# A change to a kernel

A Trainium2 kernel in raw Bass. Each change is traced through the code before it is run; then its result is given, and at the end why.

## The inputs

From the reference program:

~~~python
kernel_name = 'mk_vit_tower_d2_tok_img768_r4_58d432'
~~~

The reference program's inputs, by name, type and shape:

~~~text
x: float32 [64, 3, 224, 224]
L0_tok_W: float32 [192, 768]
L0_tok_b: float32 [192]
L0_attn_ln_w: float32 [192]
L0_attn_w_comp: float32 [192, 128]
L0_attn_w_qkv: float32 [128, 576]
L0_attn_w_reso: float32 [128, 48]
L0_attn_qn_w: float32 [16]
L0_attn_kn_w: float32 [16]
L0_attn_w_outgate: float32 [128, 192]
L0_attn_head_decay: float32 [12]
L0_attn_temperature: float32 [1]
L0_attn_w_proj: float32 [192, 192]
L0_attn_memn_w: float32 [192]
L0_attn_ffn_ln_w: float32 [192]
L0_attn_w1: float32 [192, 512]
L0_attn_w2: float32 [192, 512]
L0_attn_w3: float32 [512, 192]
L0_ffn_ln1_g: float32 [192]
L0_ffn_ln1_b: float32 [192]
L0_ffn_W1: float32 [768, 192]
L0_ffn_b1: float32 [768]
L0_ffn_ln2_g: float32 [768]
L0_ffn_ln2_b: float32 [768]
L0_ffn_W2: float32 [192, 768]
L0_ffn_b2: float32 [192]
L0_ffn_sparsity: float32 []
L1_attn_Wq: float32 [192, 192]
L1_attn_bq: float32 [192]
L1_attn_Wk: float32 [192, 192]
L1_attn_bk: float32 [192]
L1_attn_Wv: float32 [192, 192]
L1_attn_bv: float32 [192]
L1_attn_Wout: float32 [192, 192]
L1_attn_bout: float32 [192]
L1_ffn_w1: float32 [768, 192]
L1_ffn_b1: float32 [768]
L1_ffn_alpha_w1: float32 [768]
L1_ffn_alpha_a1: float32 [192]
L1_ffn_w2: float32 [192, 768]
L1_ffn_b2: float32 [192]
L1_ffn_alpha_w2: float32 [192]
L1_ffn_alpha_a2: float32 [768]
~~~

## The kernel

This version passes the check below. Parts that the changes do not touch are left out, as marked.

~~~python
from contextlib import ExitStack
import numpy as np
import concourse.bass as bass
from concourse import mybir
F32 = mybir.dt.float32
BF16 = mybir.dt.bfloat16
I32 = mybir.dt.int32
ALU = mybir.AluOpType
ACT = mybir.ActivationFunctionType
X = mybir.AxisListType.X
IMAGES, CHANNELS, SIDE, GRID = 64, 3, 224, 14
PATCH = SIDE // GRID
TOKENS = GRID * GRID
D = 192
KT = 2
KP = D // KT
PIX = CHANNELS * PATCH * PATCH
PIX_T = PIX // 128
H, DH = 12, 16
# ... lines 20 to 23 left out
HID = 768
HJ = HID // 128
HG = H // 4
EPS_LN, EPS_RMS = 1e-5, 1e-6
ROUND = 1.5 * 2.0 ** 23
QN, QP = -8.0, 7.0
# ... lines 30 to 37 left out
def reuse(eng, done, n, bufs=2):
    if isinstance(n, int) and n <= bufs:
        return
    eng.wait_ge(done, n - bufs)
def landed(n, buf, dmas=1):
    return (n + (1 - buf)) * (8 * dmas)
class Steps:
    def __init__(self, sem):
        self.sem, self.count = sem, 0
    def begin(self, eng):
        eng.sem_clear(self.sem)
        self.count = 0
    def mark(self, ins):
        self.count += 1
        ins.then_inc(self.sem, 1)
    def wait(self, eng):
        eng.wait_ge(self.sem, self.count)
    def link(self, eng, ins):
        self.mark(ins)
        self.wait(eng)
# ... lines 58 to 101 left out
def build(nc, t, out, phases=4):
# ... lines 103 to 107 left out
    with ctx:
        bank = [psum(f"bank{i}") for i in range(8)]
# ... lines 110 to 112 left out
        stored = [[sem(f"residual_{p}_stored_{i}") for i in range(2)] for p in "ABCD"]
# ... lines 114 to 119 left out
        if phases > 3:
            with nc.cleanup_on_exit():
                phase_c(nc, t, dst[1], out, bank, sem, stored[1], stored[3])
# ... lines 123 to 140 left out
def phase_a(nc, t, dst, bank, sem, stored, quant):
    with ExitStack() as ctx:
        def sb(name, shape, dt=F32):
            return ctx.enter_context(nc.sbuf_tensor("a_" + name, shape, dt))
        def s(name):
            return sem("a_" + name)
# ... lines 147 to 226 left out
        h_new = sb("h_new", [FC, 2, C, D])
        def two_chunks(b):
            return b[:, 0:2 * D].rearrange("p (c d) -> p c d", c=C)
        tok_p, wp_p, down_p = two_chunks(bank[0]), two_chunks(bank[0]), two_chunks(bank[6])
# ... lines 231 to 234 left out
        xt_p = bank[1][:KP, 0:KT * N2].rearrange("p (k n) -> p k n", k=KT)
# ... lines 236 to 246 left out
        xt_done = s("xn_transposed")
        xt_copied = s("xn_t_ready")
# ... lines 249 to 254 left out
        scaled = s("qk_scales")
# ... lines 256 to 271 left out
        pv_done = s("attention_summed")
        o_ready = s("attention_normed")
# ... lines 274 to 291 left out
        down_done = s("down_done")
        hn_ready = s("h_new_ready")
# ... lines 294 to 328 left out
        def _(sp):
# ... lines 330 to 333 left out
            def body(s0, s1, s2, s3, s4):
# ... lines 335 to 356 left out
                if s4:
                    n, p = s4
                    sp.wait_ge(hn_ready, n)
                    sp.dma_start(flat_out[n - 1], h_new[:, p]).then_inc(stored[p], 16)
            unrolled(FLATS, 5, body)
            for p in range(2):
                sp.wait_ge(stored[p], 16 * of_parity(FLATS, p))
        @block.tensor
        def _(pe):
# ... lines 366 to 405 left out
            def body(s0, s1, s2, s3, early):
                if s0:
                    n, p = s0
                    pe.wait_ge(pixels_in[p], landed(n, p, 3))
# ... lines 410 to 422 left out
                if s1:
                    n, p = s1
                    pe.wait_ge(xt_copied, n)
# ... lines 426 to 470 left out
                if s2:
                    by_token(s2[0], 0)
                    by_token(s2[0], 1).then_inc(pv_done, 1)
# ... lines 474 to 477 left out
                if s2:
                    n, p = s2
                    pe.wait_ge(o_ready, n)
                    transpose4(xt_p, o).then_inc(ot_done, 1)
# ... lines 482 to 495 left out
                if s0:
                    n, p = s0
                    pe.wait_ge(xn_ready, n * 2)
                    transpose4(xt_p, xn).then_inc(xt_done, 1)
# ... lines 500 to 516 left out
                if s3:
# ... lines 518 to 523 left out
                    last.then_inc(down_done, 1)
                if s2:
                    n, p = s2
                    pe.wait_ge(xf_ready, n)
                    if s0:
                        pe.wait_ge(xt_copied, s0[0])
                    transpose4(xt_p, xf).then_inc(xft_done, 1)
# ... lines 531 to 533 left out
        def _(act):
            act.wait_ge(constants, 16 * len(loads))
            nc.scalar.activation(decay[:, 1, :], decay[:, 0, :], ACT.Exp, scale=-1.0).then_inc(prep_a, 1)
# ... lines 537 to 550 left out
            def copy_sums(n, c):
                act.wait_ge(sums_done, (n - 1) * 2 + c + 1)
                nc.scalar.copy(sums_t[:, c, :], sums_p[c]).then_inc(sums_copied, 1)
            def body(s0, s1, s2, s3):
                if s1:
                    n, p = s1
                    act.wait_ge(lat_done, n)
                    nc.scalar.activation(lat_tanh[:], lat_p, ACT.Tanh, scale=0.5).then_inc(lat_tanhed, 1)
# ... lines 559 to 575 left out
                if s2:
                    n, p = s2
                    act.wait_ge(o_ready, n)
# ... lines 579 to 581 left out
                if s2:
                    act.wait_ge(ot_done, s2[0])
                    nc.scalar.copy(o_t[:], xt_p).then_inc(ot_copied, 1)
                if s3:
                    tanh_up(s3[0], 2)
                if s1:
                    n, p = s1
                    for c in range(C):
                        act.wait_ge(rope_ready, (n - 1) * 2 + c + 1)
                        nc.scalar.activation(qk_e[:, c], qk_x[:, c], ACT.Exp, bias=minus_one[:, 0:1]).then_inc(exp_ready, 1)
                if s3:
                    tanh_up(s3[0], 3)
                if s1:
                    n, p = s1
                    act.wait_ge(marked, n)
                    for c in range(C):
                        act.wait_ge(qkf_ready, (n - 1) * 2 + c + 1)
                        for part in range(2):
                            f = qk_f[:, p, c, part * H:part * H + H, :]
                            last = nc.scalar.activation(f[:, :, DH:2 * DH], f[:, :, 0:DH], ACT.Copy,
                                                        scale=marks[:, p, part, c:c + 1])
# ... lines 603 to 609 left out
                if s0:
                    n, p = s0
                    act.wait_ge(xt_done, n)
                    nc.scalar.copy(xn_t[:], xt_p).then_inc(xt_copied, 1)
# ... lines 614 to 630 left out
                if s2:
                    act.wait_ge(xft_done, s2[0])
                    nc.scalar.copy(xf_t[:], xt_p).then_inc(xft_copied, 1)
            pipeline(act, FLATS, 4, body)
        @block.gpsimd
        def _(pool):
            ts, tt = nc.gpsimd.tensor_scalar, nc.gpsimd.tensor_tensor
            def body(s0, s1, s2, s3):
# ... lines 639 to 659 left out
                G = [gate[:, i, :] for i in range(10)]
# ... lines 661 to 699 left out
                if s1:
# ... lines 701 to 703 left out
                    tt(G[7], G[6], G[0], ALU.mult).then_inc(amp_ready, 1)
# ... lines 705 to 730 left out
        def _(dve):
            ts, tt, stt = nc.vector.tensor_scalar, nc.vector.tensor_tensor, nc.vector.scalar_tensor_tensor
            done = [0]
            def prep(ins):
                done[0] += 1
                ins.then_inc(prep_v, 1)
                dve.wait_ge(prep_v, done[0])
# ... lines 738 to 742 left out
            nc.vector.reciprocal(exp_v, exp_v).then_inc(prep_d, 1)
# ... lines 744 to 799 left out
            def norm_x(n, p, c):
                dve.wait_ge(ln_scaled, n)
                ts(xn[:, c, :], h[:, p, c, :], mv[:, p, c, 0:1], r_both[:, p, c:c + 1],
                   ALU.subtract, ALU.mult).then_inc(xn_ready, 1)
            def body(s0, s1, s2, s3, early):
# ... lines 805 to 813 left out
                if s0:
# ... lines 815 to 817 left out
                    tt(h[:, p], tok_p, b_tok[:].unsqueeze(1).broadcast_to([FC, C, D]), ALU.add).then_inc(h_ready, 1)
# ... lines 819 to 831 left out
                if s2:
                    n, p = s2
                    dve.wait_ge(mask_ready, n * 2)
                    for c in range(C):
                        for j in range(4):
                            dve.wait_ge(st_done, (n - 1) * 8 + c * 4 + j + 1)
                            tt(scores[:, c, j * HG:(j + 1) * HG, :],
                               bank[4 + j][:, 0:HG * FC].rearrange("p (g n) -> p g n", g=HG),
                               mask[:, p, c, :].unsqueeze(1).broadcast_to([FC, HG, FC]), ALU.mult).then_inc(st_masked, 1)
# ... lines 841 to 850 left out
                if s1:
                    n, p = s1
                    dve.wait_ge(rows_loaded[p], landed(n, p, 4))
# ... lines 854 to 863 left out
                    r, half = qk_r[:, 0, :], qk_r[:, 1, :]
# ... lines 865 to 902 left out
                if s2:
                    n, p = s2
                    dve.wait_ge(pv_done, n)
# ... lines 906 to 914 left out
                    last.then_inc(o_ready, 1)
# ... lines 916 to 950 left out
                if s3:
                    n, p = s3
                    dve.wait_ge(down_done, n)
                    dve.wait_ge(hx_ready, n)
                    if not (isinstance(n, int) and n <= 2):
                        dve.wait_ge(stored[p], landed(n - 2, p))
                    tt(h_new[:, p], down_p, h_x1[:, p], ALU.add).then_inc(hn_ready, 1)
            pipeline_in_two(dve, FLATS, 4, SEARCHED + 3, body)
def phase_b(nc, t, src, dst, bank, sem, arrived, stored, quant):
    with ExitStack() as ctx:
        def sb(name, shape, dt=F32):
            return ctx.enter_context(nc.sbuf_tensor("b_" + name, shape, dt))
        def s(name):
            return sem("b_" + name)
        HALF = HID // 2
# ... lines 966 to 982 left out
        scale = sb("scale", [128, 2])
# ... lines 984 to 997 left out
        h_new = sb("h_new", [128, 2, D])
        yt_p = bank[0][:KP, 0:KT * 128].rearrange("p (k n) -> p k n", k=KT)
        up_p = [bank[1][:, 0:HALF], bank[2][:, 0:HALF]]
        gt_p = [bank[3][:, 0:3 * 128], bank[4][:, 0:3 * 128]]
        down_p = bank[5][:, 0:D]
# ... lines 1003 to 1018 left out
        yt_copied = s("y_t_ready")
        up_done = s("up_done")
        z_ready = s("z_ready")
        gelu_ready = s("gelu_ready")
# ... lines 1023 to 1029 left out
        down_done = s("down_done")
        hn_ready = s("h_new_ready")
# ... lines 1032 to 1046 left out
        def _(sp):
# ... lines 1048 to 1052 left out
            def body(s0, s1, s2, s3, s4):
# ... lines 1054 to 1058 left out
                if s4:
                    n, p = s4
                    sp.wait_ge(hn_ready, n)
                    sp.dma_start(dst_t[n - 1], h_new[:, p]).then_inc(stored[p], 16)
            pipeline(sp, TILES, 5, body)
            for p in range(2):
                sp.wait_ge(stored[p], 8 * TILES)
        @block.tensor
        def _(pe):
            pe.wait_ge(counts_done, 1)
            pe.matmul(bank[0][:, 0:4], quant.ones[:], per[:], start=True, stop=True).then_inc(summed, 1)
# ... lines 1070 to 1078 left out
            def up(n, p, half):
                if not (isinstance(n, int) and n == 1):
                    pe.wait_ge(z_ready, (n - 1) * 2)
                for k in range(KT):
                    last = pe.matmul(up_p[half], y_t[:, p, k, :], w1[:, k, half * HALF:(half + 1) * HALF],
                                     start=(k == 0), stop=(k == KT - 1))
                last.then_inc(up_done, 1)
            def body(s0, s1, s2, s3):
                if s2:
                    pe.wait_ge(yt_copied, s2[0])
# ... lines 1089 to 1106 left out
                if s3:
# ... lines 1108 to 1113 left out
                    last.then_inc(down_done, 1)
            pipeline(pe, TILES, 4, body)
        @block.scalar
        def _(act):
            def gelus(n, p, half):
                act.wait_ge(z_ready, (n - 1) * 2 + half + 1)
                hs = slice(half * HALF, (half + 1) * HALF)
                nc.scalar.activation(gelu[:, p, hs], z[:, hs], ACT.Gelu_apprx_tanh).then_inc(gelu_ready, 1)
            def body(s0, s1, s2, s3):
# ... lines 1123 to 1126 left out
                if s3:
# ... lines 1128 to 1130 left out
                    nc.scalar.copy(g_t[:, 0:3, :].rearrange("p j n -> p (j n)"), gt_p[0]).then_inc(gta_copied, 1)
                if s2:
                    gelus(*s2, 1)
                if s1:
                    n, p = s1
                    act.wait_ge(yt_done, n)
                    if not (isinstance(n, int) and n <= 2):
                        act.wait_ge(up_done, (n - 2) * 2)
                    nc.scalar.copy(y_t[:, p], yt_p).then_inc(yt_copied, 1)
            pipeline(act, TILES, 4, body)
        @block.gpsimd
        def _(pool):
# ... lines 1143 to 1149 left out
            def body(s0, s1, s2, s3):
# ... lines 1151 to 1169 left out
                if s1:
                    n, p = s1
                    reuse(pool, hn_ready, n)
                    pool.wait_ge(h_loaded[p], landed(n, p))
# ... lines 1174 to 1176 left out
        def _(dve):
            ts, tt, stt = nc.vector.tensor_scalar, nc.vector.tensor_tensor, nc.vector.scalar_tensor_tensor
            prep_v.begin(dve)
            def prep(ins):
                prep_v.link(dve, ins)
# ... lines 1182 to 1227 left out
            def bias(n, half):
                hs = slice(half * HALF, (half + 1) * HALF)
                dve.wait_ge(up_done, (n - 1) * 2 + half + 1)
                tt(z[:, hs], up_p[half], b1[:, hs], ALU.add).then_inc(z_ready, 1)
            def body(s0, s1, s2, s3):
# ... lines 1233 to 1238 left out
                if s1:
                    n, p = s1
                    dve.wait_ge(r_ready, n)
                    ts(y[:, p], h_in[:, p], mv[:, p, 0:1], r[:, p, 3:4], ALU.subtract, ALU.mult).then_inc(y_ready, 1)
                if s2:
# ... lines 1244 to 1246 left out
                    for half in range(2):
                        hs = slice(half * HALF, (half + 1) * HALF)
                        dve.wait_ge(gelu_ready, (n - 1) * 2 + half + 1)
                        last = nc.vector.bn_stats(stats2[:, half, :], gelu[:, p, hs])
                    middle_v.link(dve, last)
                    nc.vector.bn_aggr(mv2[:, p, :], stats2[:].rearrange("p a b -> p (a b)")).then_inc(mv2_ready, 1)
                if s0:
                    n, p = s0
                    front_v.begin(dve)
                    dve.wait_ge(h_loaded[p], landed(n, p))
                    front_v.link(dve, nc.vector.bn_stats(stats[:], h_in[:, p]))
                    nc.vector.bn_aggr(mv[:, p, :], stats[:]).then_inc(mv_ready, 1)
                if s3:
                    n, p = s3
                    dve.wait_ge(down_done, n)
                    dve.wait_ge(hb_ready, n)
                    if not (isinstance(n, int) and n <= 2):
                        dve.wait_ge(stored[p], landed(n - 2, p))
                    tt(h_new[:, p], down_p, h_b2[:, p], ALU.add).then_inc(hn_ready, 1)
                if s2:
                    n, p = s2
                    dve.wait_ge(r2_ready, n)
                    ts(gn[:, p], gelu[:, p], mv2[:, p, 0:1], r2[:, p], ALU.subtract, ALU.mult).then_inc(gn_ready, 1)
            pipeline(dve, TILES, 4, body)
def phase_c(nc, t, src, dst, bank, sem, arrived, stored):
    with ExitStack() as ctx:
        def sb(name, shape, dt=F32):
            return ctx.enter_context(nc.sbuf_tensor("c_" + name, shape, dt))
        def s(name):
            return sem("c_" + name)
        S = IMAGES
# ... lines 1278 to 1304 left out
        inv = sb("inv", [128, H])
# ... lines 1306 to 1308 left out
        h_mid = sb("h_mid", [128, 2, 2, D])
        ident_h = sb("ident_h", [128, 128], BF16)
        w1 = sb("w1", [KP, KT, HID])
        w2 = sb("w2", [128, HJ, D])
        alpha_w1 = sb("alpha_w1", [KP, HID])
        alpha_w2 = sb("alpha_w2", [128, D])
# ... lines 1315 to 1319 left out
        q2 = sb("q2", [128, HJ, D], BF16)
        cols = sb("cols", [128, 2, HJ])
        b2 = sb("b2", [128, D])
        means = sb("means", [128, 4])
        levels = sb("levels", [128, 3])
        inv_a1 = sb("inv_a1", [128, 2])
        f_stats = sb("f_stats", [128, 2, 6])
        f_mv = sb("f_mv", [128, 2, 2, 2])
        f_r = sb("f_r", [128, 2, 2])
        f_y = sb("f_y", [128, 2, D])
        xq = sb("xq", [128, 2, D], BF16)
        xq_t = sb("xq_t", [KP, KT, N2], BF16)
        g = sb("g", [128, 2, HJ, N2])
        hq = sb("hq", [128, 2, HJ, N2], BF16)
        f_hb = sb("f_hb", [128, 2, 2, D])
        o = sb("o", [128, 2, D])
        h_new = sb("h_new", [128, 2, 2, D])
        at_p = bank[3][:KP, 256:256 + KT * 128].rearrange("p (k n) -> p k n", k=KT)
# ... lines 1338 to 1346 stand in the diff
        constants = s("constants_loaded")
        f_constants = s("ffn_constants_loaded")
        prepped = s("prepared")
# ... lines 1350 to 1352 left out
        front_v = Steps(s("ln_steps_on_vector"))
        mv_ready = s("ln_stats")
        steps_p = Steps(s("ln_steps_on_gpsimd"))
# ... lines 1356 to 1358 left out
        yt_copied = s("y_t_ready")
# ... lines 1360 to 1362 left out
        q_ready = s("q_ready")
        k_ready = s("k_ready")
# ... lines 1365 to 1367 left out
        diff_ready = s("scores_less_maxima")
# ... lines 1369 to 1371 left out
        pv_done = s("attention_summed")
        inv_ready = s("sums_inverted")
        a_ready = s("attention_normed")
        at_done = s("attention_transposed")
# ... lines 1376 to 1378 left out
        mid_ready = s("h_between_ready")
        prep_v = Steps(s("ffn_prepare_on_vector"))
        prep_p = Steps(s("ffn_prepare_on_gpsimd"))
        inverted = s("ffn_scales_inverted")
        f_prepped = s("ffn_prepared_on_vector")
# ... lines 1384 to 1389 stand in the diff
        xt_done = s("xq_transposed")
# ... lines 1391 to 1397 stand in the diff
        down_done = s("down_done")
        o_ready = s("down_scaled")
        hn_ready = s("h_new_ready")
# ... lines 1401 to 1405 left out
        f_loads = [
            (w1[:], t["l1_w1"]), (w2[:], t["l1_w2"]),
            (alpha_w1[:], t["alpha_w1"].partition_broadcast(KP)),
            (alpha_w2[:], t["alpha_w2"].partition_broadcast(128)),
# ... lines 1410 to 1424 left out
        def _(sp):
# ... lines 1426 to 1430 left out
            def body(*d):
                for i in range(2):
                    s0, s1, s2, s3, s4 = tiles(d, i)
                    if s0:
# ... lines 1435 to 1438 left out
                        if isinstance(n, int) and n == 2:
# ... lines 1440 to 1447 left out
                if d[5]:
                    n, p = d[5]
                    sp.wait_ge(hn_ready, n)
                    for c in range(2):
                        for b in range(B):
                            sp.dma_start(rows_of(dst, 2 * n - 1 + c, b), h_new[64 * b:64 * b + 64, p, c])\
                                .then_inc(stored[p], 16)
            pipeline(sp, COUPLES, 6, body)
            for p in range(2):
                sp.wait_ge(stored[p], 64 * of_parity(COUPLES, p))
        @block.tensor
        def _(pe):
# ... lines 1460 to 1475 left out
            def up(two):
                for j in (2 * two, 2 * two + 1):
                    for k in range(KT):
                        last = pe.matmul(up_p[two][:, j % 2 * N2:(j % 2 + 1) * N2], q1[:, k, j * 128:(j + 1) * 128],
                                         xq_t[:, k, :], start=(k == 0), stop=(k == KT - 1))
                last.then_inc(up_done, 1)
            def body(*d):
                for i in range(2):
                    s0, s1, s2, s3, s4 = tiles(d, i)
                    if s2:
                        n, p = s2
                        pe.wait_ge(q_ready, n)
                        pe.wait_ge(k_ready, n)
# ... lines 1489 to 1495 stand in the diff
                                    cols_ = slice(64 * b, 64 * b + 64)
                                    last = pe.matmul(bank[4 + j][cols_, g_ * S:(g_ + 1) * S], q_t[rws, p, g_, cols_],
                                                     k_t[rws, p, g_, cols_], start=True, stop=True)
                            last.then_inc(s_done, 1)
                    if s4:
                        n, p = s4
                        pe.wait_ge(a_ready, n)
                        if s2 or s3:
                            pe.wait_ge(v_ready, (s2 or s3)[0])
# ... lines 1505 to 1526 stand in the diff
                        pe.wait_ge(at_copied, n)
                        for k in range(KT):
# ... lines 1529 to 1542 stand in the diff
                    if s3:
                        n, p = s3
# ... lines 1545 to 1552 stand in the diff
                                last = pe.transpose(pt_p[half][:, j * 128:(j + 1) * 128],
# ... lines 1554 to 1590 stand in the diff
                        for b in range(B):
                            for pair in range(PAIRS):
                                last = pe.matmul(o_p[64 * b:64 * b + 64, pair * 34:(pair + 1) * 34],
                                                 p_t[:, pair, 64 * b:64 * b + 64],
                                                 v[:, p, b, pair].rearrange("p a b -> p (a b)"),
# ... lines 1596 to 1610 stand in the diff
                    if s4:
# ... lines 1612 to 1624 stand in the diff
                        if not (isinstance(n, int) and n <= 2):
                            act.wait_ge(s_done, (n - 2) * 4)
                        for g_ in range(HG):
# ... lines 1628 to 1635 stand in the diff
                        if not (isinstance(n, int) and n <= 2):
                            act.wait_ge(pt_done, (n - 2) * 2)
                        nc.scalar.activation(probs[:, p], diff[:], ACT.Exp).then_inc(p_ready, 1)
                    if s0:
# ... lines 1640 to 1642 left out
                        nc.scalar.copy(y_t[:, p], yt_p).then_inc(yt_copied, 1)
                    if s3:
                        n, p = s3
                        for half in range(2):
                            act.wait_ge(pt_done, (n - 1) * 2 + half + 1)
                            if half == 0:
                                reuse(act, pv_done, n, 1)
                            nc.scalar.copy(p_t[:, 3 * half:3 * half + 3, :].rearrange("p j n -> p (j n)"), pt_p[half])\
# ... lines 1651 to 1656 stand in the diff
                            act.wait_ge(hq_ready, n - 2)
                        for j in range(HJ):
                            if j % 2 == 0:
                                act.wait_ge(up_done, (n - 1) * 3 + j // 2 + 1)
                            nc.scalar.activation(g[:, p, j, :], up_p[j // 2][:, j % 2 * N2:(j % 2 + 1) * N2], ACT.Gelu,
                                                 bias=cols[:, 1, j:j + 1], scale=cols[:, 0, j:j + 1]).then_inc(gelu_ready, 1)
# ... lines 1663 to 1665 left out
        def _(pool):
# ... lines 1667 to 1675 left out
            def quantize(w, q, scale, shape):
                prep_p.begin(pool)
                pool.wait_ge(inverted, 1)
                prep_p.link(pool, tt(w[:], w[:], scale[:].unsqueeze(1).broadcast_to(shape), ALU.mult))
                prep_p.link(pool, ts(w[:], w[:], QN, QP, ALU.max, ALU.min))
                ts(q[:], w[:], ROUND, -ROUND, ALU.add, ALU.add).then_inc(weights_ready, 1)
            def body(*d):
                for i in range(2):
                    s0, s1, s2, s3, s4 = tiles(d, i)
                    if s0:
                        n, p = s0
                        steps_p.begin(pool)
# ... lines 1688 to 1690 left out
                        if isinstance(n, int) and n == 4:
                            quantize(w1, q1, inv_w1, [KP, KT, HID])
                        if isinstance(n, int) and n == 5:
                            quantize(w2, q2, inv_w2, [128, HJ, D])
                    if i == 0 and d[3]:
                        n, p = d[3]
                        f_steps.begin(pool)
                        pool.wait_ge(f_mv_ready, n)
                        f_steps.link(pool, tt(f_r[:, p], f_mv[:, p, :, 1], eps[:], ALU.add))
                        f_steps.link(pool, tt(f_r[:, p], f_r[:, p], power[:], ALU.pow))
                        tt(f_r[:, p], f_r[:, p], inv_a1[:], ALU.mult).then_inc(f_r_ready, 1)
                    if s4:
                        n, p = s4
# ... lines 1704 to 1722 stand in the diff
            ts, tt = nc.vector.tensor_scalar, nc.vector.tensor_tensor
            dve.wait_ge(constants, 16 * len(loads))
            dve.wait_ge(v_preset, 2)
            ts(b_qk[:, 0, :], b_qk[:, 0, :], DH ** -0.5, None, ALU.mult).then_inc(prepped, 1)
            def prepare_ffn():
                prep_v.begin(dve)
                def prep(ins):
                    prep_v.link(dve, ins)
                dve.wait_ge(f_constants, 16 * len(f_loads))
                nc.vector.reciprocal(inv_w1[:], alpha_w1[:])
                nc.vector.reciprocal(inv_w2[:], alpha_w2[:]).then_inc(inverted, 1)
                prep(nc.vector.tensor_reduce(means[:, 0:1], alpha_a1[:], X, ALU.add))
                prep(nc.vector.tensor_reduce(means[:, 1:2], alpha_a2[:], X, ALU.add))
# ... lines 1736 to 1754 stand in the diff
                    s0, s1, s2, s3, s4 = tiles(d, i)
                    if s0:
                        n, p = s0
                        front_v.begin(dve)
# ... lines 1759 to 1773 stand in the diff
                            dve.wait_ge(s_done, (n - 1) * 4 + j + 1)
                            last = nc.vector.tensor_reduce(top[:, 3 * j:3 * j + 3],
                                                           bank[4 + j][:, 0:HG * S].rearrange("p (g n) -> p g n", g=HG),
                                                           X, ALU.max)
# ... lines 1778 to 1780 left out
                        for j in range(4):
                            last = tt(diff[:, 3 * j:3 * j + 3, :],
                                      bank[4 + j][:, 0:HG * S].rearrange("p (g n) -> p g n", g=HG),
                                      top[:, 3 * j:3 * j + 3].unsqueeze(2).broadcast_to([128, HG, S]), ALU.subtract)
                        last.then_inc(diff_ready, 1)
                    if s0:
                        n, p = s0
                        dve.wait_ge(r_ready, n)
                        reuse(dve, yt_done, n, 1)
# ... lines 1790 to 1795 stand in the diff
                        dve.wait_ge(hb_ready, n)
                        m, q = d[2]
                        reuse(dve, f_hb_ready, m)
                        tt(h_mid[:, q, p], out_p, h_b[:], ALU.add).then_inc(mid_ready, 1)
                    if s1:
                        n, p = s1
                        dve.wait_ge(k_done, n)
                        for g_ in range(HG):
# ... lines 1804 to 1820 stand in the diff
                        reuse(dve, pv_done, n)
                        for o_ in range(2):
                            rws = slice(64 * o_, 64 * o_ + 64)
                            last = tt(v[rws, p, :, :, o_, 0:DH].rearrange("p b r e -> p (b r) e"),
# ... lines 1825 to 1850 stand in the diff
    pos = np.arange(TOKENS, dtype=f)
    freq = (1.0 / 10000.0 ** (np.arange(0, DH, 2, dtype=f) / DH)).astype(f)
    angle = np.outer(pos, freq).astype(f)
# ... lines 1854 to 1858 left out
    return {
        "ident": np.eye(128, dtype=f), "rope": np.ascontiguousarray(rope, f),
        "causal": (key <= query).astype(f), "diag": diag.astype(f),
        "position": (pos + 1).reshape(2, CH).T.astype(f).copy(),
# ... lines 1863 to 1872 left out
def kernel(**inputs):
# ... lines 1874 to 1880 left out
    arrays = {
# ... lines 1882 to 1905 left out
        "alpha_w1": a["L1_ffn_alpha_w1"], "alpha_w2": a["L1_ffn_alpha_w2"],
# ... lines 1907 to 1917 left out
~~~

## The check

Each version is built for the chip and then run in the instruction-level simulator with its race detector on. The run must end, and the outputs must be finite and agree with the reference within bounds. A version can fail by a data race, a semaphore race, a deadlock, NaN or inf, wrong values, a read of memory that it has not written, or a refusal by the build. The simulator fills memory that was never written with NaN and refuses most reads of bytes that still belong to an earlier tile.

## Change 1, to the kernel above

~~~diff
--- before.py
+++ after.py
@@ -1338,9 +1338,9 @@
         yt_p = bank[0][:KP, 0:KT * 128].rearrange("p (k n) -> p k n", k=KT)
         xt_p = bank[0][:, :].bitcast(BF16)[:KP, 0:KT * N2].rearrange("p (k n) -> p k n", k=KT)
         q_p, k_p = bank[1][:, 0:HG * 128], bank[2][:, 0:HG * 128]
-        up_p = [bank[1], bank[2], bank[1]]
+        up_p = [bank[6], bank[1], bank[2]]
         pt_p = [bank[4][:, 0:3 * 128], bank[5][:, 0:3 * 128]]
-        down_p = bank[5][:, 0:2 * D].rearrange("p (c d) -> p c d", c=2)
+        down_p = bank[7][:, 0:2 * D].rearrange("p (c d) -> p c d", c=2)
         v_p = bank[3][:, 0:D]
         o_p = bank[0][:, 0:PAIRS * 2 * (DH + 1)]
         out_p = bank[3][:, 0:D]
@@ -1384,6 +1384,7 @@
         weights_ready = s("ffn_weights_quantized")
         f_front = Steps(s("ffn_ln_steps_on_vector"))
         f_steps = Steps(s("ffn_ln_steps_on_gpsimd"))
+        q_steps = Steps(s("hidden_scaled"))
         f_mv_ready = s("ffn_ln_stats")
         f_r_ready = s("ffn_ln_scale")
         xq_ready = s("xq_ready")
@@ -1391,7 +1392,6 @@
         xt_copied = s("xq_t_ready")
         up_done = s("up_done")
         gelu_ready = s("gelu_ready")
-        scaled = s("hidden_scaled")
         clipped = s("hidden_clipped")
         hq_ready = s("hq_ready")
         f_hb_ready = s("h_plus_b2")
@@ -1489,7 +1489,9 @@
                         reuse(pe, diff_ready, n, 1)
                         for j in range(4):
                             rws = slice(32 * j, 32 * j + 32)
-                            if i == 0 and j == 1 and d[5]:
+                            if i == 0 and j == 2 and d[4]:
+                                pe.wait_ge(gelu_ready, (d[4][0] - 1) * HJ + 2)
+                            if i == 0 and j == 3 and d[5]:
                                 pe.wait_ge(o_ready, d[5][0])
                             for g_ in range(HG):
                                 for b in range(B):
@@ -1505,22 +1507,10 @@
                         for k in range(KT):
                             last = pe.transpose(at_p[:, k, :], a[:, k * KP:(k + 1) * KP], ident[:])
                         last.then_inc(at_done, 1)
-                    if i == 1 and d[3]:
-                        n, p = d[3]
-                        pe.wait_ge(xq_ready, n)
-                        if s1:
-                            pe.wait_ge(yt_copied, s1[0])
-                        if s3:
-                            pe.wait_ge(a_ready, s3[0] - 1)
-                        for c in range(2):
-                            for k in range(KT):
-                                last = pe.transpose(xt_p[:, k, c * 128:(c + 1) * 128], xq[:, c, k * KP:(k + 1) * KP],
-                                                    ident_h[:])
-                        last.then_inc(xt_done, 1)
                     if s1:
                         pe.wait_ge(yt_copied, s1[0])
                         if i == 0 and d[4]:
-                            pe.wait_ge(gelu_ready, d[4][0] * HJ)
+                            pe.wait_ge(gelu_ready, (d[4][0] - 1) * HJ + 4)
                         project_qk(*s1, w_q, q_p, q_done)
                     if s4:
                         n, p = s4
@@ -1529,14 +1519,14 @@
                             last = pe.matmul(out_p, a_t[:, k, :], w_out[:, k, :], start=(k == 0), stop=(k == KT - 1))
                         last.then_inc(out_done, 1)
                     if s1:
+                        if i == 0 and d[4]:
+                            pe.wait_ge(gelu_ready, d[4][0] * HJ)
                         project_qk(*s1, w_k, k_p, k_done)
                     if s0:
                         n, p = s0
                         pe.wait_ge(y_ready, n)
                         reuse(pe, yt_copied, n, 1)
                         reuse(pe, a_ready, n, 4)
-                        if i == 1 and d[3]:
-                            pe.wait_ge(xt_copied, d[3][0])
                         for k in range(KT):
                             last = pe.transpose(yt_p[:, k, :], y[:, k * KP:(k + 1) * KP], ident[:])
                         last.then_inc(yt_done, 1)
@@ -1545,8 +1535,6 @@
                         pe.wait_ge(p_ready, n)
                         if s2:
                             pe.wait_ge(diff_ready, s2[0])
-                        elif i == 0 and d[5]:
-                            pe.wait_ge(o_ready, d[5][0])
                         for half in range(2):
                             for j in range(3):
                                 pair = half * 3 + j
@@ -1554,37 +1542,49 @@
                                                     probs[:, p, 2 * pair:2 * pair + 2, :].rearrange("p a b -> p (a b)"),
                                                     ident[:])
                             last.then_inc(pt_done, 1)
+                    if i == 1 and d[4]:
+                        n, p = d[4]
+                        pe.wait_ge(hq_ready, n)
+                        if s2:
+                            pe.wait_ge(diff_ready, s2[0])
+                        else:
+                            reuse(pe, o_ready, n, 1)
+                        for c in range(2):
+                            for j in range(HJ):
+                                last = pe.matmul(down_p[:, c, :], hq[:, p, j, c * 128:(c + 1) * 128], q2[:, j, :],
+                                                 start=(j == 0), stop=(j == HJ - 1))
+                        last.then_inc(down_done, 1)
                     if i == 1 and d[3]:
-                        pe.wait_ge(xt_copied, d[3][0])
-                        if isinstance(d[3][0], int) and d[3][0] == 1:
-                            pe.wait_ge(weights_ready, 2)
-                        if s1:
-                            pe.wait_ge(q_ready, s1[0])
-                        elif d[4]:
-                            pe.wait_ge(gelu_ready, d[4][0] * HJ)
-                        up(0)
+                        n, p = d[3]
+                        pe.wait_ge(xq_ready, n)
+                        if s0:
+                            pe.wait_ge(yt_copied, s0[0])
+                        for c in range(2):
+                            for k in range(KT):
+                                last = pe.transpose(xt_p[:, k, c * 128:(c + 1) * 128], xq[:, c, k * KP:(k + 1) * KP],
+                                                    ident_h[:])
+                        last.then_inc(xt_done, 1)
                     if s1:
                         reuse(pe, v_ready, s1[0], 1)
                         reuse(pe, mid_ready, s1[0], 3)
                         project_v(*s1, 0)
                         project_v(*s1, 1).then_inc(v_done, 1)
                     if i == 1 and d[3]:
+                        n, p = d[3]
+                        pe.wait_ge(xt_copied, n)
+                        if isinstance(n, int) and n == 1:
+                            pe.wait_ge(weights_ready, 2)
+                        if s2:
+                            pe.wait_ge(diff_ready, s2[0])
+                        else:
+                            pe.wait_ge(gelu_ready, (n - 1) * HJ)
+                        up(0)
                         if s1:
-                            pe.wait_ge(k_ready, s1[0])
+                            pe.wait_ge(q_ready, s1[0])
                         up(1)
                     if s3:
                         n, p = s3
                         pe.wait_ge(pt_copied, n * 2)
-                    if i == 1 and d[4]:
-                        n, p = d[4]
-                        pe.wait_ge(hq_ready, n)
-                        for c in range(2):
-                            for j in range(HJ):
-                                last = pe.matmul(down_p[:, c, :], hq[:, p, j, c * 128:(c + 1) * 128], q2[:, j, :],
-                                                 start=(j == 0), stop=(j == HJ - 1))
-                        last.then_inc(down_done, 1)
-                    if s3:
-                        n, p = s3
                         reuse(pe, a_ready, n, 1)
                         if s0:
                             pe.wait_ge(yt_copied, s0[0])
@@ -1596,15 +1596,12 @@
                                                  start=(pair == 0), stop=(pair == PAIRS - 1), skip_group_check=True)
                         last.then_inc(pv_done, 1)
                     if i == 1 and d[3]:
-                        pe.wait_ge(gelu_ready, (d[3][0] - 1) * HJ + 2)
+                        if s1:
+                            pe.wait_ge(k_ready, s1[0])
                         up(2)
             pipeline(pe, COUPLES, 6, body)
         @block.scalar
         def _(act):
-            def rescale(n, p, half):
-                G = g[:, p, 3 * half:3 * half + 3, :]
-                act.wait_ge(gelu_ready, (n - 1) * HJ + 3 * half + 3)
-                nc.scalar.activation(G, G, ACT.Identity, bias=levels[:, 2:3], scale=means[:, 3:4]).then_inc(scaled, 1)
             def body(*d):
                 for i in range(2):
                     s0, s1, s2, s3, s4 = tiles(d, i)
@@ -1612,13 +1609,6 @@
                         n, p = s4
                         act.wait_ge(at_done, n)
                         nc.scalar.copy(a_t[:], at_p).then_inc(at_copied, 1)
-                    if i == 0 and d[4]:
-                        rescale(*d[4], 0)
-                    if i == 1 and d[3]:
-                        n, p = d[3]
-                        act.wait_ge(xt_done, n)
-                        reuse(act, up_done, n * 3, 3)
-                        nc.scalar.copy(xq_t[:], xt_p).then_inc(xt_copied, 1)
                     if s1:
                         n, p = s1
                         act.wait_ge(q_done, n)
@@ -1628,8 +1618,6 @@
                             last = nc.scalar.activation(q_t[:, p, g_, :], q_p[:, g_ * 128:(g_ + 1) * 128], ACT.Identity,
                                                         bias=b_qk[:, 0, g_:g_ + 1], scale=DH ** -0.5)
                         last.then_inc(q_ready, 1)
-                    if i == 0 and d[4]:
-                        rescale(*d[4], 1)
                     if s2:
                         n, p = s2
                         act.wait_ge(diff_ready, n)
@@ -1651,6 +1639,9 @@
                                 .then_inc(pt_copied, 1)
                     if i == 1 and d[3]:
                         n, p = d[3]
+                        act.wait_ge(xt_done, n)
+                        reuse(act, up_done, n * 3, 3)
+                        nc.scalar.copy(xq_t[:], xt_p).then_inc(xt_copied, 1)
                         if isinstance(n, int) and n == 1:
                             act.wait_ge(f_prepped, 1)
                         if not (isinstance(n, int) and n <= 2):
@@ -1704,19 +1695,28 @@
                         pool.wait_ge(res_loaded[p], landed(n, p, B))
                         reuse(pool, mid_ready, n, 1)
                         tt(h_b[:], h_res[:, p], b_out[:], ALU.add).then_inc(hb_ready, 1)
-                    if i == 1 and d[3]:
+                    if i == 0 and d[4]:
+                        pool.wait_ge(clipped, d[4][0] * 2)
+                        reuse(pool, down_done, d[4][0])
+                    if i == 0 and d[3]:
                         n, p = d[3]
                         reuse(pool, hn_ready, n)
                         tt(f_hb[:, p, 0], h_mid[:, p, 0], b2[:], ALU.add)
-                    if i == 1 and d[4]:
-                        pool.wait_ge(clipped, d[4][0] * 2)
-                        reuse(pool, down_done, d[4][0])
-                    if i == 1 and d[3]:
+                    if i == 0 and d[4]:
+                        n, p = d[4]
+                        q_steps.begin(pool)
+                        q_steps.link(pool, ts(g[:, p], g[:, p], means[:, 3:4], ROUND, ALU.mult, ALU.add))
+                        ts(hq[:, p], g[:, p], 1.0, -ROUND, ALU.mult, ALU.add).then_inc(hq_ready, 1)
+                    if i == 0 and d[3]:
                         n, p = d[3]
                         tt(f_hb[:, p, 1], h_mid[:, p, 1], b2[:], ALU.add).then_inc(f_hb_ready, 1)
                     if i == 1 and d[4]:
                         n, p = d[4]
-                        ts(hq[:, p], g[:, p], 1.0, -ROUND, ALU.mult, ALU.add).then_inc(hq_ready, 1)
+                        pool.wait_ge(o_ready, n)
+                        pool.wait_ge(f_hb_ready, n)
+                        if not (isinstance(n, int) and n <= 2):
+                            pool.wait_ge(stored[p], landed(n - 2, p, 4))
+                        tt(h_new[:, p], o[:], f_hb[:, p], ALU.add).then_inc(hn_ready, 1)
             pipeline(pool, COUPLES, 6, body)
         @block.vector
         def _(dve):
@@ -1736,19 +1736,19 @@
                 prep(ts(means[:, 0:1], means[:, 0:1], 1.0 / D, None, ALU.mult))
                 prep(ts(means[:, 1:2], means[:, 1:2], 1.0 / HID, None, ALU.mult))
                 prep(nc.vector.reciprocal(means[:, 2:4], means[:, 0:2]))
-                prep(ts(levels[:, 1:2], means[:, 3:4], -1.0, None, ALU.mult))
-                prep(tt(levels[:, 0:1], means[:, 3:4], levels[:, 1:2], ALU.max))
-                prep(ts(levels[:, 1:2], levels[:, 0:1], -10.0, QN, ALU.mult, ALU.max))
-                prep(ts(levels[:, 0:1], levels[:, 0:1], 10.0, QP, ALU.mult, ALU.min))
-                prep(ts(levels[:, 0:2], levels[:, 0:2], ROUND, None, ALU.add))
-                prep(nc.vector.memset(levels[:, 2:3], ROUND))
+                prep(ts(levels[:, 0:1], means[:, 1:2], QP, None, ALU.mult))
+                prep(ts(levels[:, 1:2], means[:, 1:2], QN, None, ALU.mult))
+                prep(tt(levels[:, 2:3], levels[:, 0:1], levels[:, 1:2], ALU.max))
+                prep(tt(levels[:, 1:2], levels[:, 0:1], levels[:, 1:2], ALU.min))
+                prep(ts(levels[:, 0:1], levels[:, 2:3], 10.0, None, ALU.min))
+                prep(ts(levels[:, 1:2], levels[:, 1:2], -10.0, None, ALU.max))
                 prep(ts(inv_a1[:], eps[:], 0.0, means[:, 2:3], ALU.mult, ALU.add))
                 prep(ts(cols[:, 0, :], cols[:, 0, :], means[:, 0:1], None, ALU.mult))
                 prep(ts(alpha_w2[:], alpha_w2[:], means[:, 1:2], None, ALU.mult))
                 nc.vector.tensor_copy(ident_h[:], ident[:]).then_inc(f_prepped, 1)
             def clip(n, p, half):
                 G = g[:, p, 3 * half:3 * half + 3, :]
-                dve.wait_ge(scaled, (n - 1) * 2 + half + 1)
+                dve.wait_ge(gelu_ready, (n - 1) * HJ + 3 * half + 3)
                 ts(G, G, levels[:, 0:1], levels[:, 1:2], ALU.min, ALU.max).then_inc(clipped, 1)
             def body(*d):
                 for i in range(2):
@@ -1759,15 +1759,6 @@
                         dve.wait_ge(h_loaded[p], landed(n, p, B))
                         front_v.link(dve, nc.vector.bn_stats(stats[:], h_in[:, p]))
                         nc.vector.bn_aggr(mv[:, p, :], stats[:]).then_inc(mv_ready, 1)
-                    if i == 0 and d[3]:
-                        n, p = d[3]
-                        f_front.begin(dve)
-                        for c in range(2):
-                            last = nc.vector.bn_stats(f_stats[:, c, :], h_mid[:, p, c, :])
-                        f_front.link(dve, last)
-                        for c in range(2):
-                            last = nc.vector.bn_aggr(f_mv[:, p, c, :], f_stats[:, c, :])
-                        last.then_inc(f_mv_ready, 1)
                     if s2:
                         n, p = s2
                         for j in range(4):
@@ -1790,6 +1781,29 @@
                         ts(y[:], h_in[:, p], mv[:, p, 0:1], r[:, p:p + 1], ALU.subtract, ALU.mult).then_inc(y_ready, 1)
                         if isinstance(n, int) and n == 3:
                             prepare_ffn()
+                    if i == 0 and d[3]:
+                        n, p = d[3]
+                        f_front.begin(dve)
+                        dve.wait_ge(mid_ready, n * 2)
+                        for c in range(2):
+                            last = nc.vector.bn_stats(f_stats[:, c, :], h_mid[:, p, c, :])
+                        f_front.link(dve, last)
+                        for c in range(2):
+                            last = nc.vector.bn_aggr(f_mv[:, p, c, :], f_stats[:, c, :])
+                        last.then_inc(f_mv_ready, 1)
+                    if i == 0 and d[4]:
+                        clip(*d[4], 0)
+                        clip(*d[4], 1)
+                    if i == 1 and d[3]:
+                        n, p = d[3]
+                        dve.wait_ge(f_r_ready, n)
+                        for c in range(2):
+                            last = ts(f_y[:, c, :], h_mid[:, p, c, :], f_mv[:, p, c, 0:1], f_r[:, p, c:c + 1],
+                                      ALU.subtract, ALU.mult)
+                        f_front.link(dve, last)
+                        f_front.link(dve, ts(f_y[:], f_y[:], ROUND, ROUND + QP, ALU.add, ALU.min))
+                        reuse(dve, xt_done, n, 1)
+                        ts(xq[:], f_y[:], ROUND + QN, -ROUND, ALU.max, ALU.add).then_inc(xq_ready, 1)
                     if s4:
                         n, p = s4
                         dve.wait_ge(out_done, n)
@@ -1804,17 +1818,10 @@
                             last = ts(k_t[:, p, g_, :], k_p[:, g_ * 128:(g_ + 1) * 128], b_qk[:, 1, g_:g_ + 1], None, ALU.add)
                         last.then_inc(k_ready, 1)
                     if i == 1 and d[4]:
-                        clip(*d[4], 0)
-                        clip(*d[4], 1)
-                    if s3:
-                        n, p = s3
-                        dve.wait_ge(pv_done, n)
-                        o_v = o_p.rearrange("p (h e) -> p h e", e=DH + 1)
-                        nc.vector.reciprocal(inv[:], o_v[:, :, DH]).then_inc(inv_ready, 1)
-                        dve.wait_ge(inv_ready, n)
-                        reuse(dve, at_done, n, 1)
-                        tt(a[:].rearrange("p (h e) -> p h e", e=DH), o_v[:, :, 0:DH],
-                           inv[:].unsqueeze(2).broadcast_to([128, H, DH]), ALU.mult).then_inc(a_ready, 1)
+                        n, p = d[4]
+                        dve.wait_ge(down_done, n)
+                        reuse(dve, hn_ready, n, 1)
+                        tt(o[:], down_p, alpha_w2[:].unsqueeze(1).broadcast_to([128, 2, D]), ALU.mult).then_inc(o_ready, 1)
                     if s1:
                         n, p = s1
                         dve.wait_ge(v_done, n)
@@ -1825,26 +1832,15 @@
                                       v_p[rws, :].rearrange("p (r e) -> p r e", e=DH),
                                       b_v[rws].rearrange("p b (r e) -> p (b r) e", e=DH), ALU.add)
                         last.then_inc(v_ready, 1)
-                    if i == 0 and d[3]:
-                        n, p = d[3]
-                        dve.wait_ge(f_r_ready, n)
-                        for c in range(2):
-                            last = ts(f_y[:, c, :], h_mid[:, p, c, :], f_mv[:, p, c, 0:1], f_r[:, p, c:c + 1],
-                                      ALU.subtract, ALU.mult)
-                        f_front.link(dve, last)
-                        f_front.link(dve, ts(f_y[:], f_y[:], ROUND, ROUND + QP, ALU.add, ALU.min))
-                        reuse(dve, xt_done, n, 1)
-                        ts(xq[:], f_y[:], ROUND + QN, -ROUND, ALU.max, ALU.add).then_inc(xq_ready, 1)
-                    if i == 1 and d[4]:
-                        n, p = d[4]
-                        dve.wait_ge(down_done, n)
-                        reuse(dve, hn_ready, n, 1)
-                        tt(o[:], down_p, alpha_w2[:].unsqueeze(1).broadcast_to([128, 2, D]), ALU.mult).then_inc(o_ready, 1)
-                        dve.wait_ge(o_ready, n)
-                        dve.wait_ge(f_hb_ready, n)
-                        if not (isinstance(n, int) and n <= 2):
-                            dve.wait_ge(stored[p], landed(n - 2, p, 4))
-                        tt(h_new[:, p], o[:], f_hb[:, p], ALU.add).then_inc(hn_ready, 1)
+                    if s3:
+                        n, p = s3
+                        dve.wait_ge(pv_done, n)
+                        o_v = o_p.rearrange("p (h e) -> p h e", e=DH + 1)
+                        nc.vector.reciprocal(inv[:], o_v[:, :, DH]).then_inc(inv_ready, 1)
+                        dve.wait_ge(inv_ready, n)
+                        reuse(dve, at_done, n, 1)
+                        tt(a[:].rearrange("p (h e) -> p h e", e=DH), o_v[:, :, 0:DH],
+                           inv[:].unsqueeze(2).broadcast_to([128, H, DH]), ALU.mult).then_inc(a_ready, 1)
             pipeline(dve, COUPLES, 6, body)
 def shape_constants():
     f = np.float32
~~~

### Trace

1. Hunks in order.
- PSUM views: `up_p` moves from banks 1,2,1 to 6,1,2; `down_p` from bank 5 to 7.
- Semaphores: `q_steps = Steps(...)` appears, `scaled` goes.
- PE scores: waits at j==2 (`gelu_ready`) and j==3 (`o_ready`).
- PE: the old `xt` block goes, and the `project_qk` waits become +4 and `*HJ`.
- PE: the `xt_copied` wait before `yt` goes; so does the `elif` with `o_ready` before `pt`.
- PE: `down` moves before `xt`, then v, up(0), up(1), pv, up(2).
- ACT: `rescale` is removed; the `xq_t` copy moves after the `pt` copies.
- Pool: takes scaling (g in place) and `h_new`; `hq` and `f_hb` move to i==0.
- DVE: `levels` is recomputed; `clip` waits on `gelu_ready` at i==0; the LN, xq, o, v and a blocks are reordered.

2. Which tile is at each stage? `tiles` is left out. `m, q = d[2]` in the s4 block, `mid_ready, n * 2` and `reuse(pe, a_ready, n, 4)` fit tile numbers falling by one per stage. In trip T, s4 covers couple T-2 at both i, and s2 couple T-1. s1 is couple T-1's second tile at i=0 and couple T's first at i=1. s3 is T-2's second, then T-1's first. d[3]=T-3, d[4]=T-4.

3. Bank 6 holds scores j=2 and `up_p[0]`, 2*N2 = 512 fp32, exactly one bank. Take d[3]=10, d[4]=9, d[5]=8. At i=0 scores wait `gelu_ready` >= 8*6+2 = 50, the two gelus of couple 9 that read `up_p[0]`. At i=1 up(0) waits `diff_ready, s2[0]`, and DVE's max reads precede that diff. With s2 gone it waits `(n - 1) * HJ`; the last diff was awaited a trip earlier. Ordered both ways, which matters because the Trainium skill's PSUM page makes any two-engine overlap in one bank and quadrant an error.

4. Banks 1 and 2. `project_qk` for q at i=0 waits 8*6+4 = 52: gelus j=2,3 of bank 1. For k it waits 54: j=4,5 of bank 2. At i=1 up(1) waits `q_ready, s1[0]` and up(2) waits `k_ready`. In the drain, s1 can be absent at i=1 but present at i=0; s2 at i=1 is then that tile, and the scores block waited both. With both absent, up(0)'s else branch waits all earlier gelus. Nothing is left uncovered.

5. Bank 7. `down` at i=1 waits `diff_ready, s2[0]`, and couple 8's `down_p` read was awaited at i=0 by `o_ready, d[5][0]`. Without s2, `reuse(pe, o_ready, n, 1)` covers it. The next scores wait `o_ready` for couple 9. Bank 5 now holds only scores j=1 and `pt_p`, so the deleted `elif` guarded nothing that remains; `pt_copied, n * 2` precedes the next scores.

6. Bank 0 holds `yt_p`, `xt_p`, `o_p`. The removed `a_ready, s3[0] - 1` wait before `xt`: is DVE's read of `o_p` from i=0 ordered? At i=1 the s4 tile is exactly that tile, and PE begins its s4 block with `pe.wait_ge(a_ready, n)`. With s0 present, `reuse(pe, a_ready, n, 4)` says it again. ACT's `yt_p` read is covered by `yt_copied, s0[0]`, or by s1's wait when s0 is absent. PV overwrites `xt_p` only after `xt_copied`, which stands before up(0). Since `yt` now comes before `xt` in the same trip, the dropped wait has no job.

7. Numbers. For mean m>0, levels become min(7m,10) and max(-8m,-10). Dividing by m gives min(7,10/m) and max(-8,-10/m), the former bounds without ROUND. For m<0 the max/min pair swaps the ends correctly. Column 2 is written before `levels[:, 0:1]` reads it, and each `prep` waits. Pool then stores g/m + ROUND in fp32 and subtracts ROUND into bf16: small integers, exact. The Pool operands are SBUF, with a `[128,1]` scalar and an immediate. `means` reaches Pool through `clipped`, raised by DVE after preparation.

8. Shared buffer g. `clip` waits 48+3 = 51, then 54. Pool waits `clipped` 18, and its first operation is linked by `q_steps` before `hq` reads g. Each `begin` clears a count Pool itself already awaited. ACT's gelu of couple 11 into that slot waits `hq_ready` 9. `hq` slot reuse waits `down_done` 7.

9. `f_hb` at i==0 reads `h_mid` of d[3]. Who orders it when s4 is absent in the last trip? Pool's `f_mv_ready, n` comes first, and DVE raises it after `dve.wait_ge(mid_ready, n * 2)`. `h_mid` is overwritten only after `f_hb_ready` m-2, and the DVE readers are followed by the waits of `f_front.link`.

10. `h_new` on Pool waits `o_ready`, `f_hb_ready` and `stored[p]` with the former count for 4 DMAs. `o` is rewritten after `hn_ready` n-1. SP stores after `hn_ready`, so the stored wait cannot be met by a later DMA.

11. `f_front` is cleared at i=0 and linked at 1, then 2 and 3 at i=1 of the same trip; no clear intervenes. `f_r_ready` precedes the `f_y` operation; `xq` waits `xt_done` n-1.

12. Deadlock at i=0. Pool: norm, f_r, hb, then `clipped`. DVE: diff, y, stats, clips, mid, k, v, a. The clips need last trip's gelus only; mid needs hb, which Pool issues before waiting on `clipped`. No cycle there.

13. Deadlock at i=1. DVE: diff, y, xq, mid, k, o, v, a. PE: scores, at, q, out, k, yt, pt, down, xt, v, up0, up1, pv, up2. `hq` comes from i=0, so down runs and o follows. ACT copies `pt`, then xt, and up(0) proceeds. The suspicious wait is `reuse(dve, pv_done, n)` in v: s1 minus 2 is the current s3 tile, and DVE's v now precedes its a block. PV needs `a_ready` n-1, `pt_copied`, `xt_copied`, `q_ready` and the current diff, none issued by DVE after v. It runs, and v then passes. PE's `mid_ready` needs out and hb, both earlier.

14. Head of the pipeline: the first d[3] trip waits `weights_ready` 2, from tiles 4 and 5, earlier trips. For n=1, `reuse(act, up_done, 3, 3)` returns at once. Tail: the last trips run down, o and h_new without s stages, and each wait is met.

15. Weighing: no fault found in the printed lines. The riskiest access is `xt_p` over `o_p` in bank 0 with the old wait gone, closed by the s4 wait `pe.wait_ge(a_ready, n)`. What remains uncertain is in the omitted `tiles` and `project_qk`. The forecast is a pass.

Verdict before the run: it passes the check (chance of passing: 84 in 100).

### Result

The version passed the check. It also gave the right result on a Trainium2 chip.

## Why change 1 passed

A near version failed with a data race:

~~~text
RaceCondition: Single-core race (core 0)
READ(c_h_mid) without proper synchronization with prior op WRITE(c_h_mid) which is DVE instruction #7077, but this READ is only synchronized with DVE instructions through #7075.
Prior Instruction I-10327 : DVE TensorTensor wait:S[c_h_plus_b2]>=47 out=[dt.float32@c_h_mid_set+192:[[768, 128], [1, 192]]] in=[dt.float32@bank3_set:[[512, 128], [1, 192]], dt.float32@c_h_b_set:[[192, 128], [1, 192]]] op=AluOpType.add  update:S[c_h_between_ready]++1
Current Instruction I-10333 : DVE BNStats out=[dt.float32@c_f_stats_set+6:[[12, 128], [1, 6]]] in=[dt.float32@c_h_mid_set+192:[[768, 128], [1, 192]]]  update:S[c_ffn_ln_steps_on_vector]++1
~~~

From that version to this one:

~~~diff
--- before.py
+++ after.py
@@ -1785,4 +1785,5 @@
                         n, p = d[3]
                         f_front.begin(dve)
+                        dve.wait_ge(mid_ready, n * 2)
                         for c in range(2):
                             last = nc.vector.bn_stats(f_stats[:, c, :], h_mid[:, p, c, :])
~~~

`bn_stats(f_stats[:, c, :], h_mid[:, p, c, :])` reads what DVE's own `tt(h_mid[:, q, p], out_p, h_b[:], ALU.add).then_inc(mid_ready, 1)` wrote one trip earlier. The added `dve.wait_ge(mid_ready, n * 2)` waits for both tiles of the couple.

The near version lacks only that line. Its message names this pair: TensorTensor #7077 writes `c_h_mid`, and BNStats reads it while DVE is synchronised with itself only through #7075. The VectorE skill page says that AWS's compiler likewise treats a same-engine read-after-write as needing a semaphore, and that the DRAIN does not make one safe.

In the kernel before the change, the wait was incidental. After the i=1 write, DVE ran `dve.wait_ge(o_ready, n)` on its own later `tt(o[:], ...)`, which covers the write. Change 1 hands that wait to Pool. While s3 is present at i=1, `dve.wait_ge(inv_ready, n)` still comes after the write. For the last couple s3 is absent there, so nothing remains. The message points to that couple: its write carries `wait:S[c_h_plus_b2]>=47`, which `reuse(dve, f_hb_ready, m)` gives for m = 49, and 196 tokens in tiles of two, two tiles to a couple, make 49 couples. The raced pair is in the drain.

By the page's measurement one intervening DVE op removes the stale read, and others stand between here, so harm on a chip is unclear. The near version on a chip: not run.

The trace in hindsight. The forecast was right. Step 9 came nearest: it quotes `dve.wait_ge(mid_ready, n * 2)`, but only to order Pool's read of `h_mid`. It never asks whether DVE's own bn_stats needs that wait, nor lists the `dve.wait_ge(o_ready, n)` that moved off DVE. Recounted: 50, 52 and 54 for the gelus, 51 and 54 for the clips, `clipped` 18, `hq_ready` 9, `down_done` 7 all hold. Step 15 ranked bank 0 riskiest; its closing wait holds, but the near version's fault lay in `h_mid`. Step 2 rested on the omitted `tiles`, and step 15 admits `project_qk`; the pass settles the doubts about both for the checker.

To carry over. When a change moves an operation and its waits from DVE to another engine, check each DVE read of DVE-written data for a remaining semaphore wait, including the last trips, where optional stages and their waits are absent.
